# A change to a kernel

A Trainium2 kernel in raw Bass. Each change is traced through the code before it is run; then its result is given, and at the end why.

## The inputs

The reference program's inputs, by name, type and shape:

~~~text
L0_attn_x: float32 [16, 256, 128]
L0_attn_Wq: float32 [128, 128]
L0_attn_bq: float32 [128]
L0_attn_Wk: float32 [128, 32]
L0_attn_bk: float32 [32]
L0_attn_Wv: float32 [128, 32]
L0_attn_bv: float32 [32]
L0_attn_Wo: float32 [128, 128]
L0_attn_bo: float32 [128]
L0_ffn_gate_w: float32 [8, 128]
L0_ffn_experts_gate_up: float32 [8, 352, 128]
L0_ffn_experts_down: float32 [8, 128, 176]
L0_ffn_shared_gate_w: float32 [352, 128]
L0_ffn_shared_up_w: float32 [352, 128]
L0_ffn_shared_down_w: float32 [128, 352]
L0_ffn_shared_expert_gate_w: float32 [1, 128]
L1_attn_W_DQ: float32 [128, 32]
L1_attn_b_DQ: float32 [32]
L1_attn_W_UQ: float32 [32, 1024]
L1_attn_b_UQ: float32 [1024]
L1_attn_W_DKV: float32 [128, 32]
L1_attn_b_DKV: float32 [32]
L1_attn_W_UK: float32 [32, 1024]
L1_attn_b_UK: float32 [1024]
L1_attn_W_UV: float32 [32, 1024]
L1_attn_b_UV: float32 [1024]
L1_attn_W_QR: float32 [32, 256]
L1_attn_b_QR: float32 [256]
L1_attn_W_KR: float32 [128, 32]
L1_attn_b_KR: float32 [32]
L1_attn_W_O: float32 [1024, 128]
L1_attn_b_O: float32 [128]
L1_ffn_W1: float32 [128, 32]
L1_ffn_b1: float32 [32]
L1_ffn_W2: float32 [32, 8]
L1_ffn_b2: float32 [8]
L1_ffn_Wa: float32 [8, 128, 512]
L1_ffn_Wb: float32 [8, 512, 128]
~~~

## The kernel

This version passes the check below. Parts that the changes do not touch are left out, as marked.

~~~python
from collections import namedtuple
from contextlib import ExitStack
import numpy as np
import concourse.bass as bass
from concourse import mybir
F32 = mybir.dt.float32
F32R = mybir.dt.float32r
I32 = mybir.dt.int32
ALU = mybir.AluOpType
ACT = mybir.ActivationFunctionType
AX = mybir.AxisListType
P = 128
H = 128
NB, SEQ = 16, 256
NT = NB * SEQ // P
TPB = SEQ // P
TPC = 4
NC = NT // TPC
EPS = 1e-5
E0, I0, SI0, TOP0 = 8, 176, 352, 2
MT0 = -(-(E0 * I0 + SI0) // P)
NG0 = E0 + 1
GC = NG0 + 1
# ... lines 24 to 35 left out
def wait(eng, sem, value, start=0):
    if not (isinstance(value, int) and value <= 0):
        eng.wait_ge(sem, start + value)
# ... lines 39 to 57 left out
def program(nc, a, out, stages):
    ctx = ExitStack()
    with ctx:
        def sb(name, shape, dt=F32):
            return ctx.enter_context(nc.sbuf_tensor(name, shape, dt))
        def sems(prefix, which):
            return names({n: ctx.enter_context(nc.semaphore(f"{prefix}_{n}")) for n in which.split()})
        PS = ctx.enter_context(nc.psum_tensor("PS", [P, 8, 512], F32))
        def bank(k, n=1):
            return PS[:, k:k + n, :].rearrange("p b n -> p (b n)")
        X = sb("X", [P, NT, H])
        xt_at = nc.sbuf_base
        XT = sb("XT", [P, NT * P])
        XHI = sb("XHI", [P, NT * P], F32R)
        XLO = sb("XLO", [P, NT * P], F32R)
        XN = sb("XN", [P, 2, TPC, H])
# ... lines 74 to 78 left out
        WU = [sb(f"WU{i}", [P, MT0 * P], F32R) for i in range(2)]
        WD = [sb(f"WD{i}", [P, MT0, H], F32R) for i in range(2)]
        SEL = sb("SEL", [P, 2 * P], F32R)
# ... lines 82 to 84 left out
        AR = sb("AR", [P, 7936])
# ... lines 86 to 103 left out
        G = sems("all", "x_in0 x_in1 x_in2 x_in3 small_in up_in raw_in split stats_new zeroed table out_done")
        T = {}
        for name, n in SMALL.items():
            T[name] = small(n)
        T = names(T)
# ... lines 109 to 117 left out
        rev, ident, ones = T.rev, T.ident, T.ones
        block = ctx.enter_context(nc.Block())
        def keep_busy(pe, o, count):
            for _ in range(count):
                pe.matmul(o[:, 0:P], ident, ident, start=True, stop=True)
# ... lines 123 to 131 left out
        N = sems("next", "chain ln var rstd nb xn tr xt")
# ... lines 133 to 212 left out
        XTC = XT[:, 0:1024].rearrange("p (u n) -> p u n", u=2)
# ... lines 214 to 237 left out
        SHARED = (E0 * I0) // P
        def w_count(c, m):
            return 2 * c + m // SHARED + 1
        def on_act(n, c):
            return TPC if n == 0 else 0 if c < AHEAD else 2 if c < 4 else 3
# ... lines 243 to 245 left out
        def part_done(n, k):
            sem, count = x_done(n)
            return sem, count if k else count - (NC // 2 if n == 0 else TPC // TPB)
# ... lines 249 to 281 left out
        def x_stats(q):
            v = nc.vector
            v.wait_ge((G.x_in0, G.x_in1, G.x_in2, G.x_in3)[q], 16)
            for c in (2 * q, 2 * q + 1):
                for t in range(TPC):
                    last = v.bn_stats(STAT[:, c * TPC + t, :], X[:, c * TPC + t, :])
                last.then_inc(G.stats_new, 1)
        def normed_dve(n, c):
            S, D = ST[n], counts(n)
            v = nc.vector
            if on_act(n, c) == TPC:
# ... lines 293 to 297 left out
            for t in range(on_act(n, c), TPC):
                k = c * TPC + t
                last = v.tensor_scalar(XN[:, c % 2, t, :], X[:, k, :], RSTD[:, k:k + 1], NBIAS[:, k:k + 1], ALU.mult, ALU.add)
            last.then_inc(S.xn, 1)
        def f0_norm_dve(n):
# ... lines 303 to 309 left out
                stats_in(n, 1)
            else:
                stats_in(n, 1)
# ... lines 313 to 319 stand in the diff
                if n == 0 and c == 0 or n and c == NC - 3:
                    scale_in(n, 1)
                if c + 2 < NC:
                    normed_dve(n, c + 2)
                if c > 0:
                    logits_out(n, c - 1)
                if n == 0 and c == 2:
                    gate_logits(v, n, gates, 0)
                if c == 3:
                    gate_share(v, n, gates, 0)
                if c in (3, 5):
                    gate_best(v, n, gates, 0, c // 5)
                if c in (4, 6):
# ... lines 333 to 366 stand in the diff
                pe.wait_ge(S.xna, D.xna + c + 1 - (AHEAD if n else 0))
            if n and c < 2:
                pe.wait_ge(ST[n - 1].smax, NS0 * NB)
# ... lines 370 to 406 stand in the diff
            return x[:, half(h)].unsqueeze(2).to_broadcast([P, half(h).stop - half(h).start, n])
        def gate_tensors(h):
            ts = half(h)
            if h:
                return PR[:, ts], EQ[:, ts], P2[:, ts]
            return tuple(bank(6)[:, i * 64:(i + 1) * 64].rearrange("p (t e) -> p t e", t=HEAD * TPC) for i in range(3))
        def gate_logits(v, n, ch, h):
            S, ts = ST[n], half(h)
            pr, eq, p2 = gate_tensors(h)
            v.wait_ge(S.lg_dve, counts(n).lg_dve + (NC if h else HEAD))
            ch.link(v.tensor_reduce(T1[:, ts], LG[:, ts, 0:E0], AX.X, ALU.max))
            v.tensor_tensor(pr, LG[:, ts, 0:E0], bh(T1, h, E0), ALU.subtract).then_inc(S.p_max, 1)
        def gate_exps(n, h):
# ... lines 420 to 424 left out
            act.activation(SG[:, ts], LG[:, ts, E0], ACT.Exp, scale=-1.0).then_inc(S.p_exp, 1)
        def gate_share(v, n, ch, h, parts=(0, 1, 2)):
            S, D, ts = ST[n], counts(n), half(h)
            pr, eq, p2 = gate_tensors(h)
            if 0 in parts:
                v.wait_ge(S.p_exp, D.p_exp + 2 * h + 2)
                ch.link(v.tensor_reduce(T1[:, ts], pr, AX.X, ALU.add))
            if 1 in parts:
                ch.link(v.reciprocal(T2[:, ts], T1[:, ts]))
            if 2 in parts:
                ch.link(v.tensor_tensor(pr, pr, bh(T2, h, E0), ALU.mult))
        def gate_best(v, n, ch, h, k, parts=(0, 1, 2)):
            ts = half(h)
            pr, eq, p2 = gate_tensors(h)
            src = p2 if k else pr
            if 0 in parts:
                ch.link(v.tensor_reduce(T1[:, ts], src, AX.X, ALU.max))
            if 1 in parts:
                ch.link(v.tensor_tensor(eq, src, bh(T1, h, E0), ALU.is_equal))
            if 2 in parts:
                ch.link(v.tensor_tensor(eq, eq, rev.unsqueeze(1).to_broadcast([P, ts.stop - ts.start, E0]), ALU.mult))
        def gate_first(v, n, ch, h, k, parts=(0, 1, 2)):
            ts = half(h)
            pr, eq, p2 = gate_tensors(h)
            if 0 in parts:
                ch.link(v.tensor_reduce(T2[:, ts], eq, AX.X, ALU.max))
            if 1 in parts and k == 0:
                ch.link(v.tensor_tensor(OH[:, ts], eq, bh(T2, h, E0), ALU.is_equal))
            if 2 in parts and k == 0:
                ch.link(v.scalar_tensor_tensor(p2.rearrange("p t e -> p (t e)"), OH[:, ts].rearrange("p t e -> p (t e)"),
                                               -2.0, pr.rearrange("p t e -> p (t e)"), ALU.mult, ALU.add))
            if 1 in parts and k:
                ch.link(v.tensor_tensor(eq, eq, bh(T2, h, E0), ALU.is_equal))
            if 2 in parts and k:
                ch.link(v.tensor_tensor(OH[:, ts], eq, OH[:, ts], ALU.add))
        def gate_weights(v, n, ch, h, parts=(0, 1, 2, 3)):
            S, ts = ST[n], half(h)
            pr, eq, p2 = gate_tensors(h)
            if 0 in parts:
                v.tensor_tensor(WALL[:, ts, 0:E0], pr, OH[:, ts], ALU.mult)
            if 1 in parts:
                ch.link(v.tensor_scalar(SG[:, ts], SG[:, ts], 1.0, None, ALU.add))
            if 2 in parts:
# ... lines 468 to 480 stand in the diff
            for t in range(at.start // P, at.stop // P):
                last = pe.transpose(o[0:NG0, t * P - at.start:(t + 1) * P - at.start], WALL[:, t, :], ident)
# ... lines 483 to 494 stand in the diff
        LATE_ROWS = (MT0 + 9, 2 * MT0 + 8, 2 * MT0 + 11, 3 * MT0 + 8, 3 * MT0 + 11, 4 * MT0 + 8)
        def late_pe(n, c, m):
# ... lines 497 to 520 stand in the diff
            if k - 2 in LATE_ROWS:
                wt_low(n, 1 + LATE_ROWS.index(k - 2))
        def f0_norm_pe(n):
            S, D = ST[n], counts(n)
            pe = nc.tensor
            if n:
# ... lines 527 to 536 stand in the diff
        def f0_norm_act(n):
            if n == 0:
# ... lines 539 to 545 stand in the diff
                if n == 0 and c == 0:
                    root_in(n, 1)
                if c + 2 < NC:
                    normed_in(n, c + 2)
        def f0_dve(n):
# ... lines 551 to 553 left out
            def back(c):
                v.wait_ge(S.back, D.back + c + 1)
                xs = X[:, bass.ds(c * TPC, TPC), :]
                v.tensor_tensor(xs, xs, bank(7).rearrange("p (t h) -> p t h", t=TPC), ALU.add).then_inc(S.x_new, 1)
                v.wait_ge(S.x_new, D.x_new + c + 1)
                for t in range(TPC):
                    last = v.bn_stats(STAT[:, c * TPC + t, :], X[:, c * TPC + t, :])
                last.then_inc(S.st_new, 1)
                if ahead(n):
                    v.wait_ge(S.st_new, D.st_new + c + 1)
                    for k in range(c * TPC, (c + 1) * TPC):
                        last = v.bn_aggr(MV[:, k, :], STAT[:, k, :])
                    last.then_inc(N.ln, 1)
            def next_bias(c):
                ts = slice(c * TPC, (c + 1) * TPC)
                v.wait_ge(N.rstd, normed_before(n) + c + 1)
                v.scalar_tensor_tensor(NBIAS[:, ts], MV[:, ts, 0], -1.0, RSTD[:, ts], ALU.mult, ALU.mult).then_inc(N.nb, 1)
            def next_low(c):
                F, E = ST[n + 1], counts(n + 1)
                at = slice(c * 512, (c + 1) * 512)
                v.wait_ge(F.xhi, E.xhi + c + 1)
                v.tensor_tensor(XLO[:, at], bank(7), XHI[:, at].bitcast(F32), ALU.subtract).then_inc(F.xlo, 1)
                v.tensor_reduce(POOL[:, 2 * c:2 * c + 2], bank(7).rearrange("p (b q) -> p b q", b=2), AX.X, ALU.add)\
                    .then_inc(N.xt, 1)
# ... lines 578 to 583 stand in the diff
                    v.wait_ge(S.prod, D.prod + k + 1)
                    if k == 0:
                        wt_low(n, 0)
                    v.wait_ge(S.w_pe, D.w_pe + w_count(c, m))
                    wait(v, S.h_lo, k - 1, D.h_lo)
                    v.tensor_tensor(GAT[:, m % 2, :], PRD[:, m % 2, :], bank(4 + m // SHARED), ALU.mult).then_inc(S.gated, 1)
                    if m == 7 and not first:
                        back(c - 1)
                    if ahead(n) and m == 10 and not first:
# ... lines 593 to 601 left out
            if to_zones(n):
                next_low(NC - 2)
                for e in DVE_LO[0:2]:
# ... lines 605 to 610 stand in the diff
            def chunk(c):
                for m in range(MT0):
                    k = MT0 * c + m
                    g.wait_ge(S.h_hi, D.h_hi + k + 1)
# ... lines 615 to 620 stand in the diff
                        add_out_bias(g, n + 1, c - 2)
                    if to_zones(n) and c == 5 and m in (10, 12):
                        low_part(n + 1, 6, m // 12)
# ... lines 624 to 632 left out
            if ahead(n):
                next_power(g, n, NC - 1, TPC)
        def f0_act(n):
# ... lines 636 to 638 left out
            def high(c, m):
# ... lines 640 to 642 left out
                act.activation(HH[k % 3], GAT[:, m % 2, :], ACT.Copy).then_inc(S.h_hi, 1)
            def acc_copy(c):
                act.wait_ge(S.down, D.down + MT0 * c + MT0)
                wait(act, S.back, c, D.back)
                act.activation(acc(n), bank(6), ACT.Copy, scale=0.5).then_inc(S.acc_copied, 1)
            def next_normed(c, t):
# ... lines 649 to 651 left out
                k = c * TPC + t
                ins = act.activation(normed_rows(n, c)[:, t, :], X[:, k, :], ACT.Identity, scale=RSTD[:, k:k + 1],
                                     bias=NBIAS[:, k:k + 1])
                if t == TPC - 1:
                    ins.then_inc(N.xn, 1)
            def next_copy(c):
                act.wait_ge(N.tr, turned_before(n) + c + 1)
                at = slice(c * 512, (c + 1) * 512)
                if to_zones(n):
                    act.activation(XHI[:, at], bank(7), ACT.Copy).then_inc(ST[n + 1].xhi, 1)
                else:
                    act.activation(XT[:, at], bank(7), ACT.Copy).then_inc(N.xt, 1)
            def chunk(c, first):
                for m in range(MT0):
                    k = MT0 * c + m
                    if ahead(n) and m == 2 and c > 1:
                        next_copy(c - 2)
                    if m == 3 and not first:
                        acc_copy(c - 1)
# ... lines 671 to 676 stand in the diff
                        high_part(n + 1, 7, m // 7)
                    if m == 1 and first:
                        wt_high(n, 0)
# ... lines 680 to 684 left out
                    elif not first:
                        high(c - 1, MT0 - 1)
                    if ahead(n) and m > 10 and not first:
                        next_normed(c - 1, m - 11)
                    if ahead(n) and m == MT0 - 1 and not first:
                        next_normed(c - 1, TPC - 1)
# ... lines 691 to 699 left out
            acc_copy(NC - 1)
            FRONT["act"] = names(dict(next_normed=next_normed, next_copy=next_copy))
        def f0_pe(n):
# ... lines 703 to 709 stand in the diff
                last.then_inc(sem, 1)
            def up(c, m):
                k = MT0 * c + m
                wait(pe, S.silu, k - 1, D.silu)
                product(bank(m % 2), WG, m, c, S.g_pe)
                wait(pe, S.prod, k - 1, D.prod)
                product(bank(2 + m % 2), WU, m, c, S.u_pe)
# ... lines 717 to 723 stand in the diff
            def down(c, m):
# ... lines 725 to 732 stand in the diff
                                     stop=(m == MT0 - 1 and j == 2))
                last.then_inc(S.down, 1)
            def back(c):
                pe.wait_ge(S.acc_copied, D.acc_copied + c + 1)
                wait(pe, S.x_new, c, D.x_new)
                if ahead(n):
                    wait(pe, N.xt, c, turned_before(n))
                for t in range(TPC):
# ... lines 741 to 749 stand in the diff
                        down(c, m - 3)
                    elif not first:
                        down(c - 1, MT0 - 3 + m)
                    if m == 5 and not first:
# ... lines 754 to 759 left out
            def next_turn(c):
                pe.wait_ge(N.xn, normed_before(n) + c + 1)
                if c < 4:
                    pe.wait_ge(S.wt_lo, D.wt_lo + (2, 4, 6, 7)[c])
# ... lines 764 to 776 stand in the diff
            if ahead(n):
                next_turn(NC - 2)
            down(NC - 1, MT0 - 2)
# ... lines 780 to 791 left out
        XNB = XN.rearrange("p u t h -> p (u t) h")[:, 2:4, :]
# ... lines 793 to 800 left out
        QX0 = XN.rearrange("p u t h -> p (u t h)")
        QS0 = [XHI[:, u * 1024:(u + 1) * 1024] for u in range(3)]
        QH0 = XHI[:, 3072:4096]
        KS0 = [XLO[:, u * 1024:(u + 1) * 1024].rearrange("p (g k) -> p g k", g=4) for u in range(3)]
        KH0 = XLO[:, 3072:3328]
        NS0 = NH0
        def add_out_bias(g, n, c):
            g.wait_ge(N.xn, normed_before(n - 1) + c + 1)
            xs = X[:, c * TPC:(c + 1) * TPC, :]
            g.tensor_tensor(xs, xs, T.bo.unsqueeze(1).to_broadcast([P, TPC, H]), ALU.add).then_inc(ST[n].xb, 1)
# ... lines 811 to 820 left out
        def a0_pe(n):
            S = ST[n]
            pe = nc.tensor
            def key_value(b):
                pe.wait_ge(N.xt, turned_before(n - 1) + b // 2 + 1)
# ... lines 826 to 941 left out
        def a0_act(n):
# ... lines 943 to 960 left out
            def rounded(b, half):
                act.wait_ge(S.qx, 2 * b + half + 1)
                at = slice(half * 512, (half + 1) * 512)
                act.activation(QH0[:, at], QX0[:, at], ACT.Copy).then_inc(S.qh, 1)
# ... lines 965 to 971 left out
            def out_sums(b, half):
                act.wait_ge(S.av, 4 * b + 2 * half + 2)
                wait(act, S.ot, 2 * b + half - 1)
                act.activation(OS[:, half * 512:(half + 1) * 512], bank(6 + half), ACT.Copy).then_inc(S.os, 1)
            def turned(b):
                act.wait_ge(S.aot_pe, b + 1)
                wait(act, S.out, b)
                act.activation(AOT0, bank(7)[:, 0:SEQ], ACT.Copy).then_inc(S.aot, 1)
# ... lines 980 to 1013 left out
        def a0_dve(n):
# ... lines 1015 to 1045 left out
            def maxima(b):
# ... lines 1047 to 1053 left out
                v.tensor_tensor(mm[:, :, 25], MX, MH.bitcast(F32), ALU.subtract).then_inc(S.mm, 1)
# ... lines 1055 to 1173 left out
        def a1_pe(n):
            S = ST[n]
            pe = nc.tensor
            def project(b):
                pe.wait_ge(N.xt, turned_before(n - 1) + b + 1)
# ... lines 1179 to 1230 left out
            def values(b, g):
                pe.wait_ge(S.exp, NS1 * b + 4 * g + 4)
                if g == 0:
                    pe.wait_ge(S.v, b + 1)
                    wait(pe, S.ao, 2 * b - 1)
                    wait(pe, N.xt, b - 1, turned_before(n))
# ... lines 1237 to 1329 left out
        def a1_act(n):
# ... lines 1331 to 1340 left out
            def head_keys(b, q):
                act.wait_ge(S.kp_pe, NQ1 * b + q + 1)
                wait(act, S.kp_lo, NQ1 * b + q - 1)
                act.activation(KH1[:, q % 2 * 512:(q % 2 + 1) * 512], bank(4 + q % 2), ACT.Copy).then_inc(S.kp_hi, 1)
# ... lines 1345 to 1351 left out
            def out_sums(b, g):
                act.wait_ge(S.av, 2 * b + g + 1)
                wait(act, S.ot, 2 * b + g - 1)
                act.activation(OS[:, g * 512:(g + 1) * 512], bank(6 + g), ACT.Copy).then_inc(S.os, 1)
            def turned(b):
                act.wait_ge(S.aot_pe, b + 1)
                wait(act, S.out, b)
                act.activation(AOT1, bank(7), ACT.Copy).then_inc(S.aot, 1)
            def next_copy(b):
                act.wait_ge(N.tr, turned_before(n) + b + 1)
                act.activation(xf_of(b), bank(6)[:, 0:SEQ], ACT.Copy, accum_out=POOL[:, b:b + 1]).then_inc(N.xt, 1)
# ... lines 1363 to 1393 left out
        def a1_dve(n):
# ... lines 1395 to 1402 left out
            def low_inputs(b):
                v.wait_ge(S.qh, b + 1)
                wait(v, S.kp_pe, NQ1 * b)
                v.scalar_tensor_tensor(KXL1[0:64, :], projected(b)[0][0:64, 0:SEQ], B1K2[0:64, :], KXH1[0:64, :].bitcast(F32),
                                       ALU.add, ALU.subtract).then_inc(S.kl, 1)
# ... lines 1408 to 1422 left out
            def maxima(b):
# ... lines 1424 to 1431 left out
                v.tensor_tensor(MM1[:, :, MAX_AT + NH1:MAX_AT + 2 * NH1], mx, mh, ALU.subtract).then_inc(S.mm, 1)
# ... lines 1433 to 1515 left out
        def prep_sp(n):
            S = ST[n]
            nc.sync.dma_start(RAWA, a.w1[:, 0:RAW1_A]).then_inc(S.raw_in, 16)
# ... lines 1519 to 1521 left out
        def prep_pe_heads(n, r, js=range(4)):
# ... lines 1523 to 1525 left out
            pe.wait_ge(S.raw_in, 16)
            pe.wait_ge(F.gated, B.gated + (tiles0 if r else tiles0 - MT0 + SHARED))
# ... lines 1528 to 1552 left out
        def prep_act_heads(n):
# ... lines 1554 to 1556 left out
            act.wait_ge(ST[n - 1].z_lo2, DVE_LO.index(2) + 1)
            act.activation(BSA[0:64, :], bank(4, 2)[0:64, :], ACT.Copy)
        def prep_act(n):
# ... lines 1560 to 1564 left out
            act.activation(BSB[0:64, :], heads[0:64, :], ACT.Copy).then_inc(S.prep_hi, 1)
            act.activation(B1K2[0:64, :], T.b1k[0:64, :], ACT.Copy)
            act.activation(B1K2[64:P, :], T.b1k[0:64, :], ACT.Copy).then_inc(S.prep_copy, 1)
            act.wait_ge(S.prep_pe, 2)
            act.activation(cg, bank(6)[:, 0:2 * H], ACT.Copy).then_inc(S.prep_copy, 1)
            act.activation(cb[0:1, :], bank(6)[0:1, 2 * H:3 * H], ACT.Copy).then_inc(S.prep_copy, 1)
        def prep_act_bias(n):
# ... lines 1572 to 1574 left out
            act.activation(CBB, bank(6)[:, 3 * H:4 * H], ACT.Copy).then_inc(S.prep_copy, 1)
        def prep_dve(n):
# ... lines 1577 to 1581 left out
            v.tensor_tensor(BSB[96:97, :], heads[64:65, :], BSB[64:65, :].bitcast(F32), ALU.subtract).then_inc(S.prep_lo, 1)
        def prep_pool_early(n):
            S = ST[n]
            g = nc.gpsimd
            g.wait_ge(ST[stages.index("a0")].xb, NC)
# ... lines 1587 to 1652 left out
        def early_high(n, c):
# ... lines 1654 to 1656 left out
            act.wait_ge(N.xt, turned_before(n - 1) + 2 * c + 2)
            at = slice(c * 512, (c + 1) * 512)
            act.activation(XLO[:, at], XF[:, at], ACT.Copy).then_inc(S.xhi, 1)
        def early_low(n):
            S, D = ST[n], counts(n)
            g = nc.gpsimd
            for c in range(4):
                g.wait_ge(S.xhi, D.xhi + c + 1)
                at = slice(c * 512, (c + 1) * 512)
                g.tensor_tensor(XHI[:, at], XF[:, at], XLO[:, at].bitcast(F32), ALU.subtract).then_inc(S.xlo, 1)
        def split_high(n, e):
# ... lines 1668 to 1671 left out
            act.activation(ZW[:, e, :, 0, :], raw_zone(e), ACT.Copy).then_inc(S.z_hi, 1)
# ... lines 1673 to 1681 left out
        def low_part(n, e, i):
            S, D, F, B = ST[n], counts(n), ST[n - 1], counts(n - 1)
            g = nc.gpsimd
            g.wait_ge(S.z_hi, D.z_hi + HIGHS.index(e) + 1)
# ... lines 1686 to 1689 left out
        def split_low(eng, n, e, sem):
            S, D = ST[n], counts(n)
            eng.wait_ge(S.z_hi, D.z_hi + HIGHS.index(e) + 1)
            eng.tensor_tensor(ZW[:, e, :, 1, :], raw_zone(e), ZW[:, e, :, 0, :].bitcast(F32), ALU.subtract).then_inc(sem, 1)
# ... lines 1694 to 1712 left out
        def route_logits(v, n, part, o, rows):
# ... lines 1714 to 1717 left out
            v.tensor_scalar(LR[r], LR[r], R1[r], None, ALU.subtract).then_inc(ST[n].sub, 1)
# ... lines 1719 to 1758 left out
        def early_route_pe(n, m, at):
            pe = nc.tensor
            F, B = ST[n - 1], counts(n - 1)
            if m == at.tokens:
                pe.wait_ge(N.xt, turned_before(n - 1) + at.ready)
# ... lines 1764 to 1797 left out
        def f1_pe(n):
# ... lines 1799 to 1808 left out
            def up(z):
# ... lines 1810 to 1814 left out
                if z % (2 * TOP1) == 0:
                    pe.wait_ge(S.xlo, D.xlo + z // (2 * TOP1) + 1)
# ... lines 1817 to 1840 left out
            def back(b):
                pe.wait_ge(S.sum, D.sum + b + 1)
                if early(n):
                    wait(pe, N.xt, b - 1, turned_before(n))
                else:
                    wait(pe, S.x_new, b - 1, D.x_new)
                if resident and b == 0 or b == 1 and not resident:
                    pe.wait_ge(N.xt, turned_before(n))
# ... lines 1849 to 1865 left out
            for z in range(2 if resident else 0, NZ):
# ... lines 1867 to 1878 left out
                if z == 11:
                    pe.wait_ge(N.xt, turned_before(n))
# ... lines 1881 to 1894 left out
        def f1_act(n):
# ... lines 1896 to 1921 left out
            def sums(b):
                act.wait_ge(S.z_pe, D.z_pe + TOP1 * (b + 1))
                wait(act, S.back, b - 1, D.back)
                act.activation(SUMT[:, b % 2, :], bank(4 + b % 2)[:, 0:SEQ], ACT.Copy).then_inc(S.sum, 1)
# ... lines 1926 to 1950 left out
        def f1_dve(n):
# ... lines 1952 to 1972 left out
            def low(z, h):
                v.wait_ge(S.h_hi, D.h_hi + 2 * z + h + 1)
                wait(v, S.z_pe, z - 2, D.z_pe)
                at = slice(h * 512, (h + 1) * 512)
                v.scalar_tensor_tensor(LB[z % 3][:, at], bank(z % 2 * 2 + h), W48[:, z:z + 1], HB[z % 3][:, at].bitcast(F32),
                                       ALU.mult, ALU.subtract).then_inc(S.h_lo, 1)
# ... lines 1979 to 1993 left out
            def next_copy(b):
                v.wait_ge(N.tr, turned_before(n) + b + 1)
                v.tensor_copy(XF[:, b * SEQ:(b + 1) * SEQ], bank(6 + b % 2)[:, SEQ:2 * SEQ]).then_inc(N.xt, 1)
            def late_low(c):
                v.wait_ge(S.xhi, D.xhi + c + 1)
                at = slice(c * 512, (c + 1) * 512)
                v.tensor_tensor(XHI[:, at], XF[:, at], XLO[:, at].bitcast(F32), ALU.subtract).then_inc(S.xlo, 1)
# ... lines 2001 to 2077 left out
        PER, TILES0 = P // E0, E0 * I0 // P
        DOWN_RUNS = []
        for e in range(E0):
            first = TILES0 * e
            while first < TILES0 * (e + 1):
                last = min(TILES0 * (e + 1), (first // E0 + 1) * E0)
                DOWN_RUNS.append((e, first, last))
                first = last
        RAW = ar(2048, 3 * MT0 * P)
        RAWS = XT[:, 1024:1024 + MT0 * P]
        @block.sync
        def _(sp):
            xv = a.x.rearrange("b (t p) h -> p (b t) h", p=P)
            for q, sem in enumerate((G.x_in0, G.x_in1, G.x_in2, G.x_in3)):
                sp.dma_start(X[:, q * 8:(q + 1) * 8, :], xv[:, q * 8:(q + 1) * 8, :]).then_inc(sem, 16)
                if q == 1:
                    sp.dma_start(SM[:, 0:SMALL_N], a.small).then_inc(G.small_in, 16)
            w = MT0 * P
            sp.dma_start(RAW[:, 0:2 * w], a.w0[:, 0:2 * w]).then_inc(G.up_in, 16)
            sp.dma_start(RAW[:, 2 * w + E0 * I0:3 * w], a.w0[:, 2 * w + E0 * I0:3 * w]).then_inc(G.raw_in, 16)
            for e, first, last in DOWN_RUNS:
                part = slice(first % E0 * PER, (first % E0 + last - first) * PER)
                at = 2 * w + (first - TILES0 * e) * P
                sp.dma_start(RAW[e * PER:(e + 1) * PER, at:at + (last - first) * P].rearrange("t (q h) -> t q h", h=P),
                             a.w0[part, 2 * w + first // E0 * P:2 * w + (first // E0 + 1) * P]
                             .rearrange("(q t) h -> t q h", t=PER)).then_inc(G.raw_in, 16)
            sp.dma_start(RAWS, a.sel).then_inc(G.raw_in, 16)
# ... lines 2105 to 2109 left out
            for q in range(4):
                sp.wait_ge(L.x_new, counts(len(stages) - 1).x_new + runs[stages[-1]] // 4 * (q + 1))
                sp.dma_start(ov[:, q * 8:(q + 1) * 8, :], X[:, q * 8:(q + 1) * 8, :]).then_inc(G.out_done, 16)
            sp.wait_ge(G.out_done, 64)
        @block.gpsimd
        def _(g):
            g.memset(WTS[:, :].bitcast(F32), 0.0)
            g.memset(POWER, -0.5)
            g.memset(SM[:, va_at:va_at + 768], 0.0).then_inc(G.zeroed, 1)
            g.wait_ge(G.zeroed, 1)
            g.memset(SM[:, va_at + HD0:va_at + 768:32], 1.0).then_inc(G.zeroed, 1)
            g.wait_ge(G.up_in, 16)
            w, routed = MT0 * P, E0 * I0
            def dealt(i):
                return RAW[:, i * w:i * w + routed].rearrange("p (e m t) -> p m e t", e=E0, t=PER)
            def tiles(x):
                return x[:, 0:routed].rearrange("p (m e t) -> p m e t", e=E0, t=PER)
            for i, W in enumerate((WG, WU)):
                g.tensor_copy(tiles(W[0]), dealt(i))
                last = g.tensor_copy(W[0][:, routed:w], RAW[:, i * w + routed:(i + 1) * w])
            last.then_inc(G.zeroed, 1)
            g.wait_ge(G.zeroed, 3)
# ... lines 2132 to 2153 stand in the diff
        def _(act):
            act.wait_ge(G.small_in, 16)
            act.wait_ge(G.zeroed, 2)
            act.activation(LN[:, 3, 0:1], T.eps, ACT.Sqrt).then_inc(G.table, 1)
            act.wait_ge(G.table, 1)
# ... lines 2159 to 2161 left out
        def _(pe):
            pe.wait_ge(G.small_in, 16)
# ... lines 2164 to 2166 left out
        def _(v):
            x_stats(0)
            x_stats(1)
            v.wait_ge(G.small_in, 16)
# ... lines 2171 to 2252 left out
        at = h * P + 32 * (h % 4)
# ... lines 2254 to 2274 left out
~~~

## The check

Each version is built for the chip and then run in the instruction-level simulator with its race detector on. The run must end, and the outputs must be finite and agree with the reference within bounds. A version can fail by a data race, a semaphore race, a deadlock, NaN or inf, wrong values, a read of memory that it has not written, or a refusal by the build. The simulator fills memory that was never written with NaN and refuses most reads of bytes that still belong to an earlier tile.

## Change 1, to the kernel above

~~~diff
--- before.py
+++ after.py
@@ -313,7 +313,7 @@
             gates = Chain(v, S.gate_chain, D.gate_chain)
             if n:
                 gate_logits(v, n, gates, 0)
-            for c in range(3 if n else 0, NC):
+            for c in range(3 if n else 0, front(n)):
                 if n == 0:
                     copy_in(n, c)
                 low(n, c)
@@ -333,34 +333,47 @@
                     gate_first(v, n, gates, 0, c // 6)
                 if c == 6:
                     gate_weights(v, n, gates, 0)
-            logits_out(n, NC - 1)
+            logits_out(n, front(n) - 1)
+            if n == 0:
+                gate_first(v, n, gates, 0, 0)
+                gate_best(v, n, gates, 0, 1)
+                gate_first(v, n, gates, 0, 1)
+                gate_weights(v, n, gates, 0)
             return gates
-        def turned_in(c):
-            return bank(c % 4)
-        def logits_in(c):
-            return bank(4 + c % 2)[:, 0:TPC * GC]
+        FRONT_C = NC // 2
+        TURN_AT, LOGITS_AT = (0, 3, 5, 7), (3, 6, 8, 10)
+        def front(n):
+            return NC if n else FRONT_C
+        def turned_in(n, c):
+            return bank(c % 4) if c < front(n) else bank(7)
+        def logits_in(n, c):
+            return bank(4 + c % 2 if c < front(n) else 5)[:, 0:TPC * GC]
+        def behind(n, c, m, at, later=0):
+            if n or c or m - later not in at:
+                return None
+            return FRONT_C + at.index(m - later)
         def copy_in(n, c):
             S, D = ST[n], counts(n)
             v = nc.vector
             v.wait_ge(S.xhi, D.xhi + c + 1)
             wait(v, S.lg_pe, c - 1, D.lg_pe)
-            v.tensor_copy(XTC[:, c % 2, :], turned_in(c)).then_inc(S.xt, 1)
+            v.tensor_copy(XTC[:, c % 2, :], turned_in(n, c)).then_inc(S.xt, 1)
         def low(n, c):
             S, D = ST[n], counts(n)
             v = nc.vector
             v.wait_ge(S.xhi, D.xhi + c + 1)
-            v.tensor_tensor(XLO[:, c * 512:(c + 1) * 512], turned_in(c), XHI[:, c * 512:(c + 1) * 512].bitcast(F32),
+            v.tensor_tensor(XLO[:, c * 512:(c + 1) * 512], turned_in(n, c), XHI[:, c * 512:(c + 1) * 512].bitcast(F32),
                             ALU.subtract).then_inc(S.xlo, 1)
         def logits_out(n, c):
             S, D = ST[n], counts(n)
             v = nc.vector
             v.wait_ge(S.lg_pe, D.lg_pe + c + 1)
             v.tensor_copy(LG[:, c * TPC:(c + 1) * TPC, :],
-                          logits_in(c).rearrange("p (t e) -> p t e", t=TPC)).then_inc(S.lg_dve, 1)
+                          logits_in(n, c).rearrange("p (t e) -> p t e", t=TPC)).then_inc(S.lg_dve, 1)
         def turn_in(n, c):
             S, D = ST[n], counts(n)
             pe = nc.tensor
-            wait(pe, S.xlo, c - 3, D.xlo)
+            wait(pe, S.xlo, c - 3 if c < front(n) else c, D.xlo)
             if on_act(n, c) < TPC:
                 pe.wait_ge(S.xn, D.xn + c + 1)
             if on_act(n, c):
@@ -370,37 +383,39 @@
             elif n and c < 4:
                 pe.wait_ge(ST[n - 1].exp, NS0 * NB)
             for t in range(TPC):
-                last = pe.transpose(turned_in(c)[:, t * P:(t + 1) * P], XN[:, c % 2, t, :], ident)
+                last = pe.transpose(turned_in(n, c)[:, t * P:(t + 1) * P], XN[:, c % 2, t, :], ident)
             last.then_inc(S.tr, 1)
         def logits(n, c):
             S, D = ST[n], counts(n)
             pe = nc.tensor
             pe.wait_ge(S.xt, D.xt + c + 1)
-            wait(pe, S.lg_dve, c - 1, D.lg_dve)
+            wait(pe, S.lg_dve, c - 1 if c < front(n) else c, D.lg_dve)
             if n and c < 2:
                 pe.wait_ge(ST[n - 1].qs2, 2 * NB)
             for t in range(TPC):
-                last = pe.matmul(logits_in(c)[:, t * GC:(t + 1) * GC], XTC[:, c % 2, t * P:(t + 1) * P], T.gw,
+                last = pe.matmul(logits_in(n, c)[:, t * GC:(t + 1) * GC], XTC[:, c % 2, t * P:(t + 1) * P], T.gw,
                                  start=True, stop=True)
             last.then_inc(S.lg_pe, 1)
-        def normed_in(n, c):
+        def normed_in(n, c, first=0, count=TPC):
             S, D = ST[n], counts(n)
             act = nc.scalar
             act.wait_ge(S.nbias, D.nbias + (2 if c * TPC >= part_of(n, 1).start else 1))
             wait(act, S.tr, c - 1, D.tr)
-            for t in range(on_act(n, c)):
+            ts = range(first, min(first + count, on_act(n, c)))
+            for t in ts:
                 k = c * TPC + t
                 last = act.activation(XN[:, c % 2, t, :], X[:, k, :], ACT.Identity, scale=RSTD[:, k:k + 1],
                                       bias=NBIAS[:, k:k + 1])
-            last.then_inc(S.xna, 1)
+            if ts.stop == on_act(n, c):
+                last.then_inc(S.xna, 1)
         def copies_in(n, c):
             S, D = ST[n], counts(n)
             act = nc.scalar
             act.wait_ge(S.tr, D.tr + c + 1)
             if n:
                 wait(act, S.lg_pe, c - 1, D.lg_pe)
-                act.activation(XTC[:, c % 2, :], turned_in(c), ACT.Copy).then_inc(S.xt, 1)
-            act.activation(XHI[:, c * 512:(c + 1) * 512], turned_in(c), ACT.Copy).then_inc(S.xhi, 1)
+                act.activation(XTC[:, c % 2, :], turned_in(n, c), ACT.Copy).then_inc(S.xt, 1)
+            act.activation(XHI[:, c * 512:(c + 1) * 512], turned_in(n, c), ACT.Copy).then_inc(S.xhi, 1)
         def half(h):
             return slice(HEAD * TPC, NT) if h else slice(0, HEAD * TPC)
         def bh(x, h, n):
@@ -468,13 +483,13 @@
                 ch.link(v.reciprocal(T1[:, ts], SG[:, ts]))
             if 3 in parts:
                 v.tensor_copy(WALL[:, ts, E0:NG0], T1[:, ts].unsqueeze(2)).then_inc(S.w_all, 1)
-        def wt_place(r):
-            return (bank(7), slice((r + 1) * 512, (r + 2) * 512)) if r else (bank(6, 2), slice(0, 1024))
+        def wt_place(n, r):
+            return (bank(7), slice((r + 1) * 512, (r + 2) * 512)) if r else (bank(6 if n else 4, 2), slice(0, 1024))
         def wt_turn(n, r):
             S, D = ST[n], counts(n)
             pe = nc.tensor
             pe.wait_ge(S.w_all, D.w_all + (2 if r else 1))
-            o, at = wt_place(r)
+            o, at = wt_place(n, r)
             wait(pe, S.wt_lo, r, D.wt_lo)
             if r in (1, 2, 4, 6):
                 pe.wait_ge(S.x_new, D.x_new + r // 2 + 1)
@@ -483,12 +498,12 @@
             last.then_inc(S.wt_pe, 1)
         def wt_high(n, r):
             S, D = ST[n], counts(n)
-            o, at = wt_place(r)
+            o, at = wt_place(n, r)
             nc.scalar.wait_ge(S.wt_pe, D.wt_pe + r + 1)
             nc.scalar.activation(WTS[0:NG0, at], o[0:NG0, :], ACT.Copy).then_inc(S.wt_hi, 1)
         def wt_low(n, r):
             S, D = ST[n], counts(n)
-            o, at = wt_place(r)
+            o, at = wt_place(n, r)
             nc.vector.wait_ge(S.wt_hi, D.wt_hi + r + 1)
             nc.vector.tensor_tensor(WTS[32:32 + NG0, at], o[0:NG0, :], WTS[0:NG0, at].bitcast(F32),
                                     ALU.subtract).then_inc(S.wt_lo, 1)
@@ -497,24 +512,30 @@
             if MT0 * c + m in LATE_ROWS:
                 wt_turn(n, 1 + LATE_ROWS.index(MT0 * c + m))
         def late_act(n, c, m):
-            if MT0 * c + m == 5:
+            if MT0 * c + m == (5 if n else 14):
                 gate_exps(n, 1)
             if MT0 * c + m - 1 in LATE_ROWS:
                 wt_high(n, 1 + LATE_ROWS.index(MT0 * c + m - 1))
         def late_dve(n, ch, c, m):
             v = nc.vector
             k = MT0 * c + m
-            if k == 2:
+            if k == (2 if n else 12):
                 gate_logits(v, n, ch, 1)
-            if k in (6, 7):
+            if n == 0 and k == 15:
+                gate_share(v, n, ch, 1)
+            if n == 0 and k in (16, 18):
+                gate_best(v, n, ch, 1, k // 18)
+            if n == 0 and k in (17, 19):
+                gate_first(v, n, ch, 1, k // 19)
+            if n and k in (6, 7):
                 gate_share(v, n, ch, 1, ((0, 1), (2,))[k - 6])
-            if 8 <= k < 11:
+            if n and 8 <= k < 11:
                 gate_best(v, n, ch, 1, 0, (k - 8,))
-            if 11 <= k < 14:
+            if n and 11 <= k < 14:
                 gate_first(v, n, ch, 1, 0, (k - 11,))
-            if 14 <= k < 17:
+            if n and 14 <= k < 17:
                 gate_best(v, n, ch, 1, 1, (k - 14,))
-            if 17 <= k < 20:
+            if n and 17 <= k < 20:
                 gate_first(v, n, ch, 1, 1, (k - 17,))
             if k in (20, 22):
                 gate_weights(v, n, ch, 1, ((0, 1), (2, 3))[(k - 20) // 2])
@@ -527,10 +548,10 @@
                 logits(n, 2)
             else:
                 keep_busy(pe, bank(3), 6)
-            for c in range(4 if n else 0, NC):
+            for c in range(4 if n else 0, front(n)):
                 if c > 0:
                     wait(pe, S.xlo, c - 3, D.xlo)
-                    keep_busy(pe, turned_in(c), 4)
+                    keep_busy(pe, turned_in(n, c), 4)
                 turn_in(n, c)
                 if c > 0:
                     logits(n, c - 1)
@@ -539,7 +560,7 @@
                 root_in(n, 0)
                 normed_in(n, 0)
                 normed_in(n, 1)
-            for c in range(3 if n else 0, NC):
+            for c in range(3 if n else 0, front(n)):
                 copies_in(n, c)
                 if c == 3:
                     gate_exps(n, 0)
@@ -578,6 +599,11 @@
             def chunk(c, first):
                 for m in range(MT0):
                     k = MT0 * c + m
+                    if behind(n, c, m, TURN_AT, 1):
+                        copy_in(n, behind(n, c, m, TURN_AT, 1))
+                        low(n, behind(n, c, m, TURN_AT, 1))
+                    if behind(n, c, m, LOGITS_AT, 1):
+                        logits_out(n, behind(n, c, m, LOGITS_AT, 1))
                     v.wait_ge(S.silu, D.silu + k + 1)
                     v.wait_ge(S.u_pe, D.u_pe + k + 1)
                     v.tensor_tensor(PRD[:, m % 2, :], SIL[:, m % 2, :], bank(2 + m % 2), ALU.mult).then_inc(S.prod, 1)
@@ -605,6 +631,14 @@
                     split_low(v, n + 1, e, ST[n + 1].z_lo2)
             back(NC - 1)
             FRONT["dve"] = names(dict(next_bias=next_bias, next_low=next_low))
+        def split_down(g, q):
+            w = MT0 * P
+            at = slice(q * w // 4, (q + 1) * w // 4)
+            hi, lo = (W.rearrange("p m h -> p (m h)")[:, at] for W in WD)
+            raw = AR[:, 2048 + 2 * w:2048 + 3 * w][:, at]
+            g.tensor_copy(hi, raw).then_inc(G.zeroed, 1)
+            g.wait_ge(G.zeroed, 4 + q)
+            g.tensor_tensor(lo, raw, hi.bitcast(F32), ALU.subtract).then_inc(G.split, 1)
         def f0_pool(n):
             S, D = ST[n], counts(n)
             g = nc.gpsimd
@@ -615,6 +649,8 @@
                     wait(g, S.down, k - 2, D.down)
                     g.tensor_tensor(HL[k % 3], GAT[:, m % 2, :], HH[k % 3].bitcast(F32),
                                     ALU.subtract).then_inc(S.h_lo, 1)
+                    if n == 0 and k in (1, 4, 7):
+                        split_down(g, 1 + k // 3)
                     if ahead(n) and m == 7 and c > 0:
                         next_power(g, n, c - 1, TPC)
                     if to_attention(n) and m == 11 and c > 1:
@@ -671,6 +707,10 @@
                     if to_zones(n):
                         early_route_act(n + 1, k, ROUTE_F0)
                     late_act(n, c, m)
+                    if behind(n, c, m, TURN_AT, 1):
+                        copies_in(n, behind(n, c, m, TURN_AT, 1))
+                    if n == 0 and c == 0 and m in (1, 2, 4, 5):
+                        normed_in(n, 6 + m // 4, (0, 2)[m in (2, 5)], 2)
                     if to_zones(n) and c == 5 and m in (6, 8):
                         high_part(n + 1, 6, m // 8)
                     if to_zones(n) and c == NC - 1 and m in (5, 7):
@@ -703,7 +743,11 @@
             S, D = ST[n], counts(n)
             pe = nc.tensor
             f0_norm_pe(n)
+            def split_part(n, c, m, up):
+                if n == 0 and c == 0:
+                    pe.wait_ge(G.split, 2 + min(m // 4, 2) + m // SHARED if up else 1)
             def product(out, w, m, c, sem):
+                split_part(n, c, m, w is WU)
                 for j, (i, x) in enumerate(((0, XHI), (0, XLO), (1, XHI))):
                     last = pe.matmul(out, w[i][:, m * P:(m + 1) * P], x[:, bass.ds(c * 512, 512)],
                                      start=(j == 0), stop=(j == 2))
@@ -717,7 +761,8 @@
             def gates(c, s):
                 pe.wait_ge(S.wt_lo, D.wt_lo + max(1, c))
                 if c == 0:
-                    pe.wait_ge(S.lg_dve, D.lg_dve + NC)
+                    pe.wait_ge(S.lg_dve, D.lg_dve + (NC if s else front(n)))
+                    pe.wait_ge(G.split, 6)
                 wait(pe, S.gated, MT0 * c if s else MT0 * (c - 1) + SHARED, D.gated)
                 pe.matmul(bank(4 + s), SEL[:, s * P:(s + 1) * P], WTS[:, bass.ds(c * 512, 512)],
                           start=True, stop=True).then_inc(S.w_pe, 1)
@@ -725,8 +770,8 @@
                 k = MT0 * c + m
                 if m == 0:
                     wait(pe, S.acc_copied, c, D.acc_copied)
-                if k == 0:
-                    pe.wait_ge(G.split, 2)
+                if n == 0 and c == 0:
+                    pe.wait_ge(G.split, 7 + ((m + 1) * P - 1) // (MT0 * P // 4))
                 pe.wait_ge(S.h_lo, D.h_lo + k + 1)
                 for j, (i, h) in enumerate(((0, HH), (0, HL), (1, HH))):
                     last = pe.matmul(bank(6), WD[i][:, m, :], h[k % 3], start=(m == 0 and j == 0),
@@ -741,9 +786,17 @@
                     last = pe.transpose(bank(7)[:, t * P:(t + 1) * P], acc(n)[:, t * P:(t + 1) * P], ident)
                 last.then_inc(S.back, 1)
             def chunk(c, first):
+                if c == 1:
+                    pe.wait_ge(S.xlo, D.xlo + NC)
                 for m in range(MT0):
                     if not first or m > 1:
                         up(c, m)
+                    if behind(n, c, m, TURN_AT):
+                        turn_in(n, behind(n, c, m, TURN_AT))
+                    if behind(n, c, m, LOGITS_AT):
+                        logits(n, behind(n, c, m, LOGITS_AT))
+                    if n == 0 and first and m == 1:
+                        keep_busy(pe, bank(6), 10)
                     if m in (2 if first else 0, SHARED):
                         gates(c, m // SHARED)
                     if m >= 3:
@@ -764,13 +817,17 @@
                 for t in range(TPC):
                     last = pe.transpose(bank(7)[:, t * P:(t + 1) * P], normed_rows(n, c)[:, t, :], ident)
                 last.then_inc(N.tr, 1)
-            pe.wait_ge(G.split, 1)
-            pe.wait_ge(S.xlo, D.xlo + NC - 1)
+            pe.wait_ge(S.xlo, D.xlo + front(n) - 1)
+            if n == 0:
+                logits(n, front(n) - 1)
             up(0, 0)
-            logits(n, NC - 1)
-            wt_turn(n, 0)
-            pe.wait_ge(S.xlo, D.xlo + NC)
+            if n:
+                logits(n, front(n) - 1)
+                wt_turn(n, 0)
+            pe.wait_ge(S.xlo, D.xlo + front(n))
             up(0, 1)
+            if n == 0:
+                wt_turn(n, 0)
             for c in range(NC):
                 chunk(c, c == 0)
             down(NC - 1, MT0 - 3)
@@ -2132,22 +2189,16 @@
             for i, W in enumerate((WG, WU)):
                 for at in range(0, TILES0, 4):
                     m = slice(at, min(at + 4, TILES0))
-                    g.tensor_tensor(tiles(W[1])[:, m], dealt(i)[:, m], tiles(W[0])[:, m].bitcast(F32), ALU.subtract)
-                last = g.tensor_tensor(W[1][:, routed:w], RAW[:, i * w + routed:(i + 1) * w], W[0][:, routed:w].bitcast(F32),
-                                       ALU.subtract)
-                if i == 0:
-                    g.wait_ge(G.raw_in, 16 * (2 + len(DOWN_RUNS)))
-                    g.tensor_copy(SEL[:, 0:P].rearrange("p (e t) -> p e t", e=E0),
-                                  RAWS[:, 0:routed].rearrange("p (e i) -> p e i", e=E0)[:, :, 0:PER])
-                    g.tensor_copy(SEL[:, P:2 * P], RAWS[:, routed:routed + P])
-            last.then_inc(G.split, 1)
-            hi, lo = (W.rearrange("p m h -> p (m h)") for W in WD)
-            g.tensor_copy(hi, RAW[:, 2 * w:3 * w]).then_inc(G.zeroed, 1)
-            g.wait_ge(G.zeroed, 4)
-            for at in range(0, w, w // 4):
-                last = g.tensor_tensor(lo[:, at:at + w // 4], RAW[:, 2 * w + at:2 * w + at + w // 4],
-                                       hi[:, at:at + w // 4].bitcast(F32), ALU.subtract)
-            last.then_inc(G.split, 1)
+                    last = g.tensor_tensor(tiles(W[1])[:, m], dealt(i)[:, m], tiles(W[0])[:, m].bitcast(F32), ALU.subtract)
+                    if i:
+                        last.then_inc(G.split, 1)
+                g.tensor_tensor(W[1][:, routed:w], RAW[:, i * w + routed:(i + 1) * w], W[0][:, routed:w].bitcast(F32),
+                                ALU.subtract).then_inc(G.split, 1)
+            g.wait_ge(G.raw_in, 16 * (2 + len(DOWN_RUNS)))
+            g.tensor_copy(SEL[:, 0:P].rearrange("p (e t) -> p e t", e=E0),
+                          RAWS[:, 0:routed].rearrange("p (e i) -> p e i", e=E0)[:, :, 0:PER])
+            g.tensor_copy(SEL[:, P:2 * P], RAWS[:, routed:routed + P]).then_inc(G.split, 1)
+            split_down(g, 0)
             for n, kind in enumerate(stages):
                 {"f0": f0_pool, "f1": f1_pool, "a0": a0_pool, "a1": a1_pool}[kind](n)
         @block.scalar
~~~

### Trace

1. The diff, in order.
 - `f0_norm_dve`: for n=0 the loop stops at `front(n)`=4, then the gate chain finishes after it.
 - `turned_in`/`logits_in`: late chunks 4..7 use bank 7 and bank 5. `behind` maps PE steps to chunks. `turn_in` and `logits` have stricter waits.
 - `normed_in` can run in parts.
 - `wt_place(0,0)` moves from banks 6,7 to banks 4,5.
 - `late_act`/`late_dve`: new steps for n=0.
 - f0 DVE, Pool, ACT and PE chunks gain late front work and `split_down`.
 - `G.split` is counted finely, and `WD` is split in quarters.
 - The first waits in `f0_pe` are reordered. The Pool prologue is reordered, with SEL after the WG and WU splits.

2. Constants. MT0 = ceil(1760/128) = 14, SHARED = 11, NC = 8. The 64-column gate tensors with 8 experts give HEAD*TPC = 8, so HEAD = 2. `behind` returns 4..7, never 0, so its truth tests are sound.

3. Do the `G.split` values match their producers? The WG tail gives 1. WU pieces at 0, 4, 8 give 2, 3, 4, its tail 5, SEL 6, and `split_down(g, 0)` 7. `2 + min(m // 4, 2) + m // SHARED` gives 2 for m=0, 3 for m=4, 4 for m=10 and 5 for m=11 and 13. Each covers the tile read. `gates` waits for 6, which is SEL. The counts agree.

4. `WD` quarters are 448 columns. `down` waits for `7 + ((m+1)*128-1)//448`: m=0 gives 7, m=3 gives 8 (columns 384..511 cross 448), m=7 gives 9, m=10 and 13 give 10. Pool runs quarters 1, 2, 3 after k=1, 4, 7. Can this deadlock? `down(0,3)` is issued at PE m=6, and Pool k=1 needs only `h_hi` 2. `down(0,10)` needs Pool k=7, which waits for `down` 5. Both are reachable. `G.zeroed` stands at 3 before `split_down`, whose waits 4, 5, 6, 7 follow its own increments.

5. Is the raw down region still intact at k=7? It is AR columns 5632..7423, and the layout of AR for the hidden tiles is left out. GAT is written only after `w_pe`, hence after split 6. The first HH writes were not ordered after the old split 2 either. HL writes formerly followed the whole split on Pool and now interleave with it. SIL can also be written earlier relative to the WU raw reads. The printed lines show no overlap, so this stays a residual risk.

6. Front for n=0. PE turns chunks 0..3 into banks 0..3. `xlo` >= 3 precedes `up(0, 0)` (banks 0 and 2), and `xlo` >= 4 precedes `up(0, 1)` (banks 1 and 3). DVE's `low` waits for `xhi` and follows `copy_in`, so all readers are covered. `logits(3)` needs `xt` 4 and `lg_dve` 2, both met. DVE at c=3 runs share and best 0. The loop's tail then runs first 0, best 1, first 1 and weights, the old order. `gate_exps(n, 0)` still runs at ACT c=3.

7. Does `wt_turn(0,0)` in banks 4,5 meet live logits? It waits for `w_all` 1, which follows `logits_out(3)` on the strictly FIFO DVE. `gates(0,0)` overwrites bank 4 only after `wt_lo` 1, and `wt_low` itself waits for `wt_hi`. `keep_busy(pe, bank(6), 10)` overwrites gate scratch, but the last reader is before `w_all`. No bank is open to two engines there; the Trainium skill's PSUM page asks for this separation by bank and quadrant.

8. Late chunks, bank 7. Chunk 4: PE m=0 waits for `xlo` 4 and `xna` 5; ACT copies at m=1 after `tr` 5; DVE k=1 waits for `xhi` 5. Chunk 5: PE m=3 waits for `xlo` 5. Chunk 6: m=5 waits for `xlo` 6, supplied at DVE k=4. Chunk 7: m=7 waits for `xlo` 7, supplied at k=6. Every rewrite of bank 7 follows its last reader.

9. XN for 6 and 7. ACT m=1,2 fills chunk 6 after `tr` 5, so buffer 0 is free. At m=4,5 it fills chunk 7 after `tr` 6. The second part has `ts.stop` = 4 and increments `xna` to 7 and then 8. For later n, the range stops at `on_act` (2 for chunks 2 and 3, 3 for chunks 4 to 7), still one increment.

10. XTC and bank 5. `copy_in(7)` at k=8 needs `lg_pe` 6, from `logits(5)` at PE m=6. `logits(4)` waits for `lg_dve` 4 and follows `gates(0,0)`, hence `wt_lo` 1, so the transposes in bank 5 have been read. `logits(7)` at m=10 waits for `lg_dve` 7, and `logits_out(7)` is at k=11. `gates(0, 1)` overwrites bank 5 at m=11 only after `lg_dve` 8, since `NC if s` applies.

11. Is there a cycle? DVE k=0 waits for `wt_hi`, which ACT reaches at m=1 after `tr` 5; PE issues that turn needing nothing from DVE k=0. Then `gates(0,0)` after `up(0, 2)` needs `prod` 1, already given before `wt_low`. At m=4, ACT needs `tr` 6 from PE m=3, which needs `prod` 2, from k=1. At m=11 PE needs `prod` 10, and DVE k=11 starts with `logits_out(7)`, whose producer is at PE m=10. No cycle closes.

12. Second gate half. `gate_logits` at k=12 needs `lg_dve` 8, ready from k=11. ACT k=14 supplies `gate_exps`, and DVE k=15 waits for it. k=16..19 alternate best and first with indices 0,0,1,1. Weights stay at 20 and 22, ahead of the first late row at 23.

13. Chunk 1 waits for `xlo` 8 before its products and before `back` touches bank 7. Late X reads cover chunks 6 and 7, while the first residual writes chunk 0. For n>=1 the removed split waits are already behind PE in program order.

14. The body of `normed_dve` for full ACT chunks is left out. It is called for chunks up to 5 now and nothing printed depends on the missing calls, since `turn_in` skips `xn` at `on_act` = TPC.

15. Forecast: the version should pass. The riskiest new access is the reuse of bank 5 by late logits between transposes and gates, closed by `wt_lo` in `gates` and by `NC if s`. The unprinted AR layout keeps some doubt.

Verdict before the run: it passes the check (chance of passing: 80 in 100).

### Result

The version passed the check. It also gave the right result on a Trainium2 chip.

## Why change 1 passed

A near version deadlocked:

~~~text
DeadlockException: Deadlock detected!
simulate(): machine quiescent with 12 timeline(s) still parked — deadlock:
  Core 0: DVE waits for PE, PE waits for DVE.
  Core 0: DVE is stuck at I-18949 (TensorTensor, kernel.py:615): f0_w_pe (Sem142) is 0 and must be >= 1. PE I-7813 (Matmult, kernel.py:767) would add 1, but comes 6 instructions after I-7805, where PE is stuck; 31 more instructions would add to it.
  Core 0: PE is stuck at I-7805 (EventSemaphore, just before kernel.py:386): f0_xlo (Sem131) is 4 and must be >= 5. DVE I-18954 (TensorTensor, kernel.py:365) would add 1, but comes 3 instructions after I-18949, where DVE is stuck; 11 more instructions would add to it.
[cut]
~~~

From that version to this one (the hunks that bear on the fault; 3 others are left out):

~~~diff
--- before.py
+++ after.py
@@ -342,5 +342,5 @@
             return gates
         FRONT_C = NC // 2
-        TURN_AT, LOGITS_AT = (0, 2, 4, 6), (3, 5, 7, 9)
+        TURN_AT, LOGITS_AT = (0, 3, 5, 7), (3, 6, 8, 10)
         def front(n):
             return NC if n else FRONT_C
@@ -484,11 +484,11 @@
             if 3 in parts:
                 v.tensor_copy(WALL[:, ts, E0:NG0], T1[:, ts].unsqueeze(2)).then_inc(S.w_all, 1)
-        def wt_place(r):
-            return (bank(7), slice((r + 1) * 512, (r + 2) * 512)) if r else (bank(6, 2), slice(0, 1024))
+        def wt_place(n, r):
+            return (bank(7), slice((r + 1) * 512, (r + 2) * 512)) if r else (bank(6 if n else 4, 2), slice(0, 1024))
         def wt_turn(n, r):
             S, D = ST[n], counts(n)
             pe = nc.tensor
             pe.wait_ge(S.w_all, D.w_all + (2 if r else 1))
-            o, at = wt_place(r)
+            o, at = wt_place(n, r)
             wait(pe, S.wt_lo, r, D.wt_lo)
             if r in (1, 2, 4, 6):
~~~

The tightest place is the order of PE work at the start of the first f0 stage. DVE at k=0 waits for `S.w_pe` 1 before its `GAT` product, and only `gates(0, 0)`, issued by PE at m=2, supplies it. `low(4)`, which raises `S.xlo` to 5, stands at k=1 on DVE, behind that product. `turn_in(0, 5)` waits for `S.xlo` 5, because chunk 4 used bank 7 before it. So chunk 5 must be turned after `gates(0, 0)`. `TURN_AT = (0, 3, 5, 7)` does this: m=2 has the gates and m=3 the turn.

With `(0, 2, 4, 6)` the turn is issued at m=2 before `gates(c, m // SHARED)`. The message shows this cycle: PE stuck with `f0_xlo` 4 against 5, DVE stuck with `f0_w_pe` 0 against 1, each supplier behind the other's stuck instruction. The rule comes from the code and the message: a queue cannot reach a supplier placed behind its own unmet wait.

`wt_place` also moved the first transposes to banks 4 and 5. With `bank(6, 2)`, `turn_in(0, 4)` would write bank 7 at m=0 with no wait for `wt_high` or `wt_low` to have read it.

The trace in hindsight. The forecast was right. Steps 8, 10 and 11 carry it, though none closes the deciding edge: step 8 gives "PE m=3 waits for `xlo` 5" without naming its supplier at DVE k=1, and step 11 places `gates(0,0)` after `up(0, 2)` without saying that it must precede that wait. The recounts hold: `G.split` 1 to 10, `G.zeroed` 4 to 7, `xlo` 6 at k=4 and 7 at k=6, `lg_pe` 6 from m=6, `lg_dve` 8 at k=11. Step 7 rightly closes banks 4 and 5. Step 5 rested on the left-out AR layout and step 14 on a left-out body; the run reported no fault in either.

To carry over. When late work that waits on another engine is put into an in-order loop, check in each trip whether it stands ahead of the instruction that the other engine needs before it can supply that wait, and check that the bank it reuses has been read.
